# A change to a kernel

A Trainium2 kernel in raw Bass. Each change is traced through the code before it is run; then its result is given, and at the end why.

## The inputs

From the reference program:

~~~python
kernel_name = 'mk_prb_d1_jaxref_r8_89fa24'
~~~

The reference program's inputs, by name, type and shape:

~~~text
L0_attn_hidden_states: float32 [2, 1024, 512]
L0_attn_Wq: float32 [512, 4096]
L0_attn_bq: float32 [4096]
L0_attn_Wk: float32 [512, 1024]
L0_attn_bk: float32 [1024]
L0_attn_Wv: float32 [512, 1024]
L0_attn_bv: float32 [1024]
L0_attn_Wo: float32 [4096, 512]
L0_attn_bo: float32 [512]
L0_ffn_W_base: float32 [512, 512]
L0_ffn_b_base: float32 [512]
L0_ffn_W_gate: float32 [8, 512]
L0_ffn_W_thr: float32 [1, 512]
L0_ffn_b_thr: float32 [1]
L0_ffn_A: float32 [8, 16, 512]
L0_ffn_B: float32 [8, 512, 16]
~~~

## The kernel

This version passes the check below. Parts that the changes do not touch are left out, as marked.

~~~python
import concourse.bass as bass
from concourse import mybir
from contextlib import ExitStack
B, S, HID = 2, 1024, 512
H, GROUPS, D = 32, 8, 128
RH = H // GROUPS
E, R = 8, 16
P = 128
KT = HID // P
ST = S // P
CH = 512
TC = CH // P
SLOTS = TC + ST
# ... lines 14 to 20 stand in the diff
MAX_THR = 1.0 / 8.0
SCALING = 2.0
UNITS = 2 * RH + 2
PRE_UNITS = 4
def chunk_block(s):
    return (0, s) if s < TC else (1, s - TC)
# ... lines 27 to 29 left out
def score_tile(s):
    if s < 3:
        return False, TC + 1 + s
    if 7 <= s < 11:
        return True, s - 7
    if s == 11:
        return True, TC
# ... lines 37 to 43 stand in the diff
    if r == 1 and has_next and s in (5, 7):
        found.append(("vproj", 2 + s // 7))
    if r == RH - 1 and has_next and s == 10:
        found.append(("vturn", 2))
    if r >= 2 or has_prev:
        slots = OUT_SLOTS[r]
        if s in slots:
            found.append(("out", 0 if r >= 2 else -1,
                          (len(OUT_SLOTS[r - 1]) if r % 2 else 0) + slots.index(s)))
    return found
def proj_target(j):
    ahead, j = divmod(j, UNITS)
    if j < PRE_UNITS:
        return ("k", "q")[j % 2], j // 2, ahead * RH
    return "q", j % 2, (j - PRE_UNITS) // 2 + 1 + ahead * RH
def build(nc, x, wq, wk, wv, wo, bqkv, bo, wbase, bbase, wgate, bthr, badapt, tables, rinv_row, out):
# ... lines 60 to 64 left out
    with ctx:
        def sb(name, shape, dt=f32):
            return ctx.enter_context(nc.sbuf_tensor(name, shape, dt))
        def sem(name):
            return ctx.enter_context(nc.semaphore(name))
        HI, LO = 0, 1
        xnT = sb("xnT", [P, 2, KT, S], f32r)
        kT = sb("kT", [P, 2, S], f32r)
        qT = sb("qT", [P, 2, S], f32r)
        v = sb("v", [P, 2, ST, D], f32r)
        ctxT = sb("ctxT", [P, 2, RH, S], f32r)
        acc = sb("acc", [P, ST, HID])
        prob = sb("prob", [P, TC * CH + TC * S])
        probT = sb("probT", [P, LAG, 2, CH], f32r)
# ... lines 79 to 81 left out
        wv_parts = sb("wv_parts", [P, 2, KT, D], f32r)
# ... lines 83 to 86 left out
        biased = sb("biased", [P, 2, CH])
        rotated = sb("rotated", [P, 2, CH])
        crossed = sb("crossed", [P, 2, CH])
        vT = sb("vT", [P, S])
        rinv_wide = sb("rinv_wide", [P, 2, CH])
        normed = sb("normed", [P, CH])
        cos_sin = sb("cos_sin", [P, 2, S])
# ... lines 94 to 97 left out
        bias = sb("bias", [P, GROUPS * NB + 3])
        bias_now = sb("bias_now", [P, NB])
        neg_max = sb("neg_max", [P, ST])
        row_sum = sb("row_sum", [P, ST])
        rinv = sb("rinv", [P, ST])
        stats = sb("stats", [P, ST, 6])
        moments = sb("moments", [P, 6, ST])
        rstd = sb("rstd", [P, 4, ST])
# ... lines 106 to 110 left out
        def prob_tile(i):
            if i < TC:
                return prob[:, i * CH:(i + 1) * CH]
            at = TC * CH + (i - TC) * S
            return prob[:, at:at + S]
        ffn = ctxT[:, :, :, :].rearrange("p a r s -> p (a r s)")
        wb_parts = ffn[:, 0:2 * KT * HID].rearrange("p (a k n) -> p a k n", a=2, k=KT)
        at = 2 * KT * HID
        wg_parts = ffn[:, at:at + 2 * KT * NGATE].rearrange("p (a k n) -> p a k n", a=2, k=KT)
        at += 2 * KT * NGATE
        ba_parts = ffn[:, at:at + 2 * HID].rearrange("p (a n) -> p a n", a=2)
        gated_parts = v[:, :, 0, :]
        wb_raw = prob[:, 0:KT * HID].rearrange("p (k n) -> p k n", k=KT)
        at = KT * HID
        wg_raw = prob[:, at:at + KT * NGATE].rearrange("p (k n) -> p k n", k=KT)
        at += KT * NGATE
        ba_raw = prob[:, at:at + HID]
# ... lines 128 to 132 left out
        gated = vT[:, 0:2 * P].rearrange("p (a n) -> p a n", a=2)
        scores = ctx.enter_context(nc.psum_tensor("scores", [P, 4, CH], f32))
        turned = ctx.enter_context(nc.psum_tensor("turned", [P, LAG, CH], f32))
        attended = ctx.enter_context(nc.psum_tensor("attended", [P, CH], f32))
        shared = ctx.enter_context(nc.psum_tensor("shared", [P, CH], f32))
        def score_bank(i):
            if i < TC:
# ... lines 140 to 150 stand in the diff
        var_ready = sem("var_ready")
        rstd_ready = sem("rstd_ready")
        stat_step = sem("stat_step")
        sqrt_done = sem("sqrt_done")
        xn_ready = sem("xn_ready")
# ... lines 156 to 193 left out
        proj_lo = sem("proj_lo")
        v_done = sem("v_done")
        v_biased = sem("v_biased")
        v_turned = sem("v_turned")
        v_hi = sem("v_hi")
# ... lines 199 to 206 stand in the diff
            return G * (RH * SLOTS) + (r * SLOTS + s)
        def chunk_no(G, r, c):
            return G * (2 * RH) + (2 * r + c)
        def head_no(G, r):
            return G * RH + r
# ... lines 212 to 215 left out
        def out_no(G, p, t):
            return G * (2 * ST) + (p * ST + t)
        def wait_shared_bank(eng, G, unit):
            kind = unit[0]
            if kind == "proj":
                eng.wait_ge(proj_biased, unit_no(G, unit[1]) + 1)
            elif kind == "vproj":
                eng.wait_ge(v_biased, v_no(G, unit[1]) + 1)
            elif kind == "vturn":
# ... lines 225 to 240 stand in the diff
                    sp.wait_ge(wq_split, head_no(G, r) * 2)
                sp.dma_start(wq_raw[:, :, :], wq[bass.ds(g * RH + r, 1), :, :, :]
                             .rearrange("o p k d -> (o p) k d")).then_inc(wq_in, 16)
            def load_k(g, G, ahead):
                if ahead:
                    sp.wait_ge(wk_split, (G + ahead) * 2)
                sp.dma_start(wk_raw[:, :, :], wk[bass.ds(g + ahead, 1), :, :, :]
                             .rearrange("o p k d -> (o p) k d")).then_inc(wk_in, 16)
            def load_v(g, G, ahead):
                if ahead:
                    sp.wait_ge(wv_split, (G + ahead) * 2)
                sp.dma_start(wv_raw[:, :, :], wv[bass.ds(g + ahead, 1), :, :, :]
                             .rearrange("o p k d -> (o p) k d")).then_inc(wv_in, 16)
            def load_o(g, G, p, first=False):
                if not first:
# ... lines 256 to 261 stand in the diff
                sp.dma_start(rinv_row[c, :, :], rinv[:, c * TC:(c + 1) * TC]).then_inc(rinv_out, 16)
# ... lines 263 to 274 stand in the diff
                G0 = b * GROUPS
                load_k(0, G0, 0)
                load_v(0, G0, 0)
                load_q(0, G0, 0, True)
                load_q(0, G0, 1)
# ... lines 280 to 290 left out
                                load_k(g, G, 1)
                        if r == 0 or r < RH - 1 and has_next:
                            load_q(g, G, r + 3)
                group(0, G0, False, True)
                with sp.Fori(1, GROUPS - 1) as g:
# ... lines 296 to 307 stand in the diff
                zeros = zero[:, 0:1]
                for _ in raw.shape[2:]:
                    zeros = zeros.unsqueeze(2)
                pool.tensor_tensor(hi, raw, zeros.to_broadcast(list(raw.shape)), ALU.add)\
                    .then_inc(done, 1)
                pool.wait_ge(done, count + 1)
                pool.tensor_tensor(lo, raw, hi.bitcast(f32), ALU.subtract).then_inc(done, 1)
            def split_q(G, r):
# ... lines 316 to 319 left out
                split(wq_parts[:, HI, :, :], wq_parts[:, LO, :, :], wq_raw[:, :, :],
                      wq_split, head_no(G, r) * 2)
            def split_k(G, ahead):
# ... lines 323 to 325 left out
                split(wk_parts[:, HI, :, :], wk_parts[:, LO, :, :], wk_raw[:, :, :],
                      wk_split, (G + ahead) * 2)
            def split_v(G, ahead):
# ... lines 329 to 331 left out
                split(wv_parts[:, HI, :, :], wv_parts[:, LO, :, :], wv_raw[:, :, :],
                      wv_split, (G + ahead) * 2)
            def split_o(G, p, has_prev):
                pool.wait_ge(wo_in, (G * 2 + (p + 1)) * 16)
                if has_prev:
                    pool.wait_ge(out_done, out_no(G, p - 1, 0))
                split(wo_parts[:, p, HI, :, :], wo_parts[:, p, LO, :, :], wo_raw[:, :, :],
                      wo_split, (G * 2 + p) * 2)
            def rotate(G, j):
# ... lines 341 to 345 left out
                pool.tensor_tensor(rotated[:, a, :], biased[:, a, :],
                                   cos_sin[:, 0, c * CH:(c + 1) * CH], ALU.mult)\
                    .then_inc(proj_cos, 1)
            def rotated_low(G, j):
                what, c, _ = proj_target(j)
                to = (qT if what == "q" else kT)[:, :, c * CH:(c + 1) * CH]
                pool.wait_ge(proj_hi, unit_no(G, j) + 1)
                pool.tensor_tensor(to[:, LO, :], rotated[:, j % 2, :], to[:, HI, :].bitcast(f32),
                                   ALU.subtract).then_inc(proj_lo, 1)
            def ctx_low(G, r, c):
                to = ctxT[:, :, r % RH, c * CH:(c + 1) * CH]
                pool.wait_ge(ctx_hi, chunk_no(G, r, c) + 1)
                pool.tensor_tensor(to[:, LO, :], normed[:, :], to[:, HI, :].bitcast(f32),
                                   ALU.subtract).then_inc(ctx_lo, 1)
            def group(G, has_prev, has_next):
                for r in range(RH):
                    for s in range(SLOTS):
# ... lines 363 to 366 left out
                        for u in units_of(r, s - PART_LAG, has_prev, has_next):
                            if u[0] == "proj":
                                rotated_low(G, u[1])
                        for u in units_of(r, s, has_prev, has_next):
                            if u[0] == "proj":
# ... lines 372 to 377 left out
                            split_o(G, 0, has_prev)
                        if s == 10 and r == 2 and has_next:
                            split_k(G, 1)
                        if s == 2 and r == 2:
                            split_o(G, 1, has_prev)
# ... lines 383 to 397 stand in the diff
                split_q(G0, 1)
                group(G0, False, True)
                with pool.Fori(1, GROUPS - 1) as g:
# ... lines 401 to 407 stand in the diff
                return act.activation(to, source, ACT.Copy)
            def exponentials(G, r, i, first):
                n = (i + 1) * P
                c = i // TC
                act.wait_ge(max_ready, tile_no(G, r, i) + 1)
# ... lines 413 to 416 left out
                act.activation(prob_tile(i)[:, 0:n], score_bank(i)[:, 0:n], ACT.Exp,
                               bias=neg_max[:, i:i + 1], accum_out=row_sum[:, i:i + 1])\
                   .then_inc(exp_done, 1)
            def block_high(G, r, s, first):
# ... lines 421 to 424 left out
                copy(probT[:, a, HI, at:CH], turned[:, a, at:CH]).then_inc(block_hi, 1)
            def projected(G, j):
                what, _, r = proj_target(j)
                if j < PRE_UNITS:
                    column = bias[:, GROUPS * NB + (what == "k"):GROUPS * NB + 1 + (what == "k")]
                else:
                    column = bias_now[:, r - 1:r] if what == "q" else bias_now[:, RH:RH + 1]
                    act.wait_ge(bias_moved, G + 1)
                act.wait_ge(proj_done, unit_no(G, j) + 1)
# ... lines 434 to 440 stand in the diff
                to = (qT if what == "q" else kT)[:, HI, c * CH:(c + 1) * CH]
                act.wait_ge(proj_rotated, unit_no(G, j) + 1)
                if j >= PRE_UNITS:
                    i = TC - 1 if what == "q" and c == 0 else ST - 1
                    act.wait_ge(scored, tile_no(G, r - 1, i) + 1)
                copy(to, rotated[:, j % 2, :]).then_inc(proj_hi, 1)
            def v_projected(G, k):
                c = k % 2
                act.wait_ge(v_done, v_no(G, k) + 1)
# ... lines 450 to 456 stand in the diff
            def v_high(G, k, has_prev):
                u = k % 2
                act.wait_ge(v_turned, v_no(G, k) + 1)
# ... lines 460 to 466 stand in the diff
                    act.wait_ge(out_done, out_no(G, r // 2 - 1, 0))
                copy(ctxT[:, HI, r % RH, c * CH:(c + 1) * CH], normed[:, :]).then_inc(ctx_hi, 1)
            def group(G, g, has_prev, has_next):
                for r in range(RH):
                    first = not r and not has_prev
                    for s in range(SLOTS):
# ... lines 473 to 484 left out
                        for u in units_of(r, s, has_prev, has_next):
                            if u[0] == "proj":
                                projected(G, u[1])
                            if u[0] == "vproj":
                                v_projected(G, u[1])
                            if u[0] == "vturn":
                                v_high(G, u[1], has_prev)
                        for u in units_of(r, s - PART_LAG, has_prev, has_next):
                            if u[0] == "proj":
# ... lines 494 to 508 stand in the diff
                             turned[:, k % 2, :].rearrange("p (k s) -> p k s", k=KT))\
                            .then_inc(x_hi, 1)
                    if k >= 2:
                        act.wait_ge(gated_turned, T - 1)
                        if k > 2:
                            act.wait_ge(moe_done, T - 2)
                        copy(gated_parts[:, HI, :], shared[:, 0:P]).then_inc(gated_hi, 1)
                    if 1 <= k <= ST:
                        bank = scores[:, 2 + (k - 1) % 2, :]
                        act.wait_ge(gate_max, T)
                        act.activation(gate[:, 0, :], bank[:, E * R:E * R + E], ACT.Exp,
                                       bias=thr[:, 0:1], accum_out=thr[:, 1:2])\
                           .then_inc(gate_exp, 1)
# ... lines 522 to 527 stand in the diff
                projected(G0, 2)
                rotated_high(G0, 1)
                projected(G0, 3)
                rotated_high(G0, 2)
                v_projected(G0, 0)
                v_projected(G0, 1)
                rotated_high(G0, 3)
                v_high(G0, 0, False)
                move_bias(0)
                for i in range(TC + 1):
                    exponentials(G0, 0, i, True)
                group(G0, 0, False, True)
                with act.Fori(1, GROUPS - 1) as g:
# ... lines 541 to 547 stand in the diff
                dve.wait_ge(scored, tile_no(G, r, i) + 1)
                dve.reduce_max(neg_max[:, i:i + 1], score_bank(i)[:, 0:(i + 1) * P], AX.X,
                               negate=True).then_inc(max_ready, 1)
            def inverse(G, r, c, first):
                dve.wait_ge(exp_done, tile_no(G, r, TC * c + TC - 1) + 1)
                if not first:
# ... lines 554 to 556 left out
            def block_low(G, r, s):
                a, at = s % 2, block_start(s)
                dve.wait_ge(block_hi, slot_no(G, r, s) + 1)
                dve.tensor_tensor(probT[:, a, LO, at:CH], turned[:, a, at:CH],
                                  probT[:, a, HI, at:CH].bitcast(f32), ALU.subtract)\
                   .then_inc(block_lo, 1)
            def cross(G, j):
# ... lines 564 to 569 left out
                for to, of in ((0, half), (half, 0)):
                    dve.tensor_tensor(crossed[to:to + half, a, :], biased[of:of + half, a, :],
                                      cos_sin[of:of + half, 1, c * CH:(c + 1) * CH], ALU.mult)\
                       .then_inc(proj_sin, 1)
            def rotate(G, j):
                n, a = unit_no(G, j), j % 2
                dve.wait_ge(proj_cos, n + 1)
                dve.wait_ge(proj_sin, n * 2 + 2)
                dve.tensor_tensor(rotated[:, a, :], rotated[:, a, :], crossed[:, a, :], ALU.add)\
                   .then_inc(proj_rotated, 1)
            def v_low(G, k):
# ... lines 581 to 587 stand in the diff
                dve.wait_ge(block_used, slot_no(G, r, TC - 1 if c == 0 else SLOTS - 1) + 1)
                dve.wait_ge(rinv_in, (n + 1) * 16)
                if not first:
                    dve.wait_ge(ctx_lo, n)
                dve.tensor_tensor(normed[:, :].rearrange("p (t q) -> p t q", t=TC),
                                  attended[:, :].rearrange("p (t q) -> p t q", t=TC),
# ... lines 594 to 596 left out
            def add_out(G, p, t):
                dve.wait_ge(out_done, out_no(G, p, t) + 1)
                dve.wait_ge(out_added, out_no(G, p - 1, t) + 1)
                dve.tensor_tensor(acc[:, t, :], acc[:, t, :], shared[:, :], ALU.add)\
                   .then_inc(out_added, 1)
            def add_out_first(G, t):
                dve.wait_ge(out_done, out_no(G, 0, t) + 1)
                dve.tensor_tensor(acc[:, t, :], acc[:, t, :], shared[:, :], ALU.add)\
                   .then_inc(out_added, 1)
            def group(G, has_prev, has_next):
                for r in range(RH):
                    first = not r and not has_prev
                    for s in range(SLOTS):
# ... lines 610 to 616 left out
                        for u in units_of(r, s - 2, has_prev, has_next):
                            if u[0] == "proj":
# ... lines 619 to 623 left out
                        for u in units_of(r, s - 1, has_prev, has_next):
                            if u[0] == "proj":
                                cross(G, u[1])
                        for u in units_of(r, s, has_prev, has_next):
                            if u[0] == "vturn":
                                v_low(G, u[1])
                            if u[0] == "out":
                                if has_prev:
# ... lines 632 to 638 stand in the diff
               .then_inc(const_ok, 1)
            with dve.Fori(0, B) as b:
# ... lines 641 to 649 stand in the diff
                    even, odd = stats[:, four, 0:3], stats[:, four, 3:6]
                    dve.tensor_tensor(moments[:, 0, four], even[:, :, 1], odd[:, :, 1], ALU.add)
                    dve.tensor_tensor(moments[:, 1, four], even[:, :, 1], odd[:, :, 1],
                                      ALU.subtract)
                    chained(dve.tensor_tensor(moments[:, 2, four], even[:, :, 2], odd[:, :, 2],
                                              ALU.add), stat_step, b * 14 + (7 * h + 2))
                    dve.tensor_scalar(moments[:, 3, four], moments[:, 0, four], 0.5, None,
                                      ALU.mult)
                    dve.tensor_tensor(moments[:, 4, four], moments[:, 1, four],
                                      moments[:, 1, four], ALU.mult)
                    chained(dve.tensor_scalar(moments[:, 5, four], moments[:, 2, four],
                                              1.0 / HID, EPS, ALU.mult, ALU.add),
                            stat_step, b * 14 + (7 * h + 3))
                    chained(dve.scalar_tensor_tensor(rstd[:, 0, four], moments[:, 4, four], 0.25,
                                                     moments[:, 5, four], ALU.mult, ALU.add),
                            var_ready, b * 2 + (h + 1))
                    dve.wait_ge(sqrt_done, b * 2 + (h + 1))
                    chained(dve.reciprocal(rstd[:, 2, four], rstd[:, 1, four]),
                            stat_step, b * 14 + (7 * h + 4))
                    chained(dve.tensor_tensor(rstd[:, 3, four], rstd[:, 2, four],
                                              rstd[:, 2, four], ALU.mult),
                            stat_step, b * 14 + (7 * h + 5))
                    chained(dve.tensor_tensor(rstd[:, 3, four], rstd[:, 3, four],
                                              rstd[:, 0, four], ALU.mult),
                            stat_step, b * 14 + (7 * h + 6))
                    chained(dve.tensor_scalar(rstd[:, 3, four], rstd[:, 3, four], -0.5, 1.5,
                                              ALU.mult, ALU.add),
                            stat_step, b * 14 + (7 * h + 7))
                    chained(dve.tensor_tensor(rstd[:, 2, four], rstd[:, 2, four],
                                              rstd[:, 3, four], ALU.mult),
                            rstd_ready, b * 2 + (h + 1))
                def normalised(t):
                    T = b * ST + t
                    if t >= 2:
                        dve.wait_ge(x_turned, T - 1)
                    dve.tensor_scalar(xn[:, t % 2, :], acc[:, t, :], moments[:, 3, t:t + 1],
                                      rstd[:, 2, t:t + 1], ALU.subtract, ALU.mult)\
                       .then_inc(xn_ready, 1)
                def gating(t):
                    T = b * ST + t
                    bank = scores[:, 2 + t % 2, :]
# ... lines 691 to 693 left out
                    dve.reduce_max(thr[:, 0:1], bank[:, E * R:E * R + E], AX.X, negate=True)\
# ... lines 695 to 700 left out
                    step(dve.tensor_scalar(gate[:, 1, :], gate[:, 0, :], thr[:, 3:4], thr[:, 6:7],
                                           ALU.mult, ALU.subtract), 4)
# ... lines 703 to 707 left out
                    chained(dve.tensor_scalar(gate[:, 3, :], gate[:, 2, :], thr[:, 9:10], SCALING,
                                              ALU.mult, ALU.mult), weight_step, T * 2 + 2)
                    if t >= 2:
                        dve.wait_ge(gated_turned, T - 1)
                    dve.tensor_tensor(gated[:, t % 2, :].rearrange("p (e r) -> p e r", e=E),
# ... lines 713 to 719 stand in the diff
                    if k + 1 < ST:
                        normalised(k + 1)
                    if k < ST:
                        dve.wait_ge(x_hi, T + 1)
                        part = xnT[:, :, :, k * P:(k + 1) * P]
                        dve.tensor_tensor(part[:, LO, :, :],
# ... lines 726 to 731 stand in the diff
                                          gated_parts[:, HI, :].bitcast(f32), ALU.subtract)\
                           .then_inc(gated_lo, 1)
                    if 1 <= k <= ST:
# ... lines 735 to 740 stand in the diff
                        dve.wait_ge(moe_done, T - 1)
                        dve.wait_ge(bias_added, T - 1)
# ... lines 743 to 748 stand in the diff
                v_low(G0, 0)
                for i in range(TC + 1):
                    row_max(G0, 0, i)
                dve.wait_ge(ffn_added, b * ST + ST)
                group(G0, False, True)
                with dve.Fori(1, GROUPS - 1) as g:
                    group(b * GROUPS + g, True, True)
                last = G0 + (GROUPS - 1)
                group(last, True, False)
# ... lines 758 to 764 stand in the diff
                for n, (a, c) in enumerate(((HI, HI), (HI, LO), (LO, HI))):
                    mm = pe.matmul(to, lhs[a], rhs[c], start=first and n == 0,
                                   stop=last and n == 2)
                return mm
            def parts(t, *at):
                return t[(slice(None), HI, *at)], t[(slice(None), LO, *at)]
            def score(G, r, i, first):
# ... lines 772 to 780 left out
                bank = score_bank(i)
                q = parts(qT, slice(i * P, (i + 1) * P))
                n = (i + 1) * P
                for at in range(0, n, CH):
                    to = min(at + CH, n)
                    diagonal = to == n
                    mm = product(bank[:, at:to], q, parts(kT, slice(at, to)), last=not diagonal)
                    if diagonal:
                        mm = pe.matmul(bank[:, n - P:n], ident_b[:, :], mask_b[:, :],
                                       start=False, stop=True)
                mm.then_inc(scored, 1)
            def turn_block(G, r, s, first):
# ... lines 793 to 797 left out
                for i in range(block_start(s) // P, TC):
                    mm = pe.matmul(turned[:, s % 2, i * P:(i + 1) * P],
                                   prob_tile(TC * c + i)[:, j * P:(j + 1) * P], ident[:, :],
                                   is_transpose=True)
                mm.then_inc(block_turned, 1)
            def attend(G, r, s, first):
# ... lines 804 to 807 left out
                    pe.wait_ge(v_lo, v_no(G, s // (2 * TC)) + 1)
                pe.wait_ge(block_lo, slot_no(G, r, s) + 1)
                at = block_start(s)
                product(attended[:, at:CH], parts(v, j),
                        (probT[:, s % 2, HI, at:CH], probT[:, s % 2, LO, at:CH]),
# ... lines 813 to 818 stand in the diff
                else:
# ... lines 820 to 842 stand in the diff
            def project_out(G, p, t):
                pe.wait_ge(ctx_lo, chunk_no(G, 2 * p + 1, t // TC) + 1)
                pe.wait_ge(wo_split, G * 4 + (2 * p + 2))
                for h in range(2):
                    r = (2 * p + h) % RH
                    mm = product(shared[:, :], parts(ctxT, r, slice(t * P, (t + 1) * P)),
                                 (wo_parts[:, p % 2, HI, h, :], wo_parts[:, p % 2, LO, h, :]),
                                 first=h == 0, last=h == 1)
                mm.then_inc(out_done, 1)
            def unit(G, u):
                if u[0] == "proj":
                    project(G, u[1])
                elif u[0] == "vproj":
                    project_v(G, u[1])
                elif u[0] == "vturn":
# ... lines 858 to 860 left out
            def group(G, has_prev, has_next):
                previous = ("out", -2, ST - 1) if has_prev else ("vturn", 0)
# ... lines 863 to 882 left out
            with pe.Fori(0, B) as b:
                for k in range(ST + 2):
                    T = b * ST + k
                    if k < ST:
# ... lines 887 to 889 left out
                        for i in range(KT):
                            mm = pe.matmul(turned[:, k % 2, i * P:(i + 1) * P],
                                           xn[:, k % 2, i * P:(i + 1) * P], ident[:, :],
                                           is_transpose=True)
                        mm.then_inc(x_turned, 1)
                    if k >= 2:
                        pe.wait_ge(gated_ready, T - 1)
                        if k > 2:
                            pe.wait_ge(gated_lo, T - 2)
                        pe.matmul(shared[:, 0:P], gated[:, k % 2, :], ident[:, :],
                                  is_transpose=True).then_inc(gated_turned, 1)
# ... lines 901 to 907 stand in the diff
                            pe.wait_ge(gated_ready, T - 2)
                        for i in range(KT):
                            mm = product(scores[:, 2 + t % 2, 0:NGATE], parts(xnT, i, tile),
# ... lines 911 to 922 stand in the diff
                                (gated_parts[:, HI, :], gated_parts[:, LO, :]),
                                (ba_parts[:, HI, :], ba_parts[:, LO, :]),
# ... lines 925 to 938 stand in the diff
                    score(G0, 0, i, True)
                group(G0, False, True)
                with pe.Fori(1, GROUPS - 1) as g:
                    group(b * GROUPS + g, True, True)
                last = G0 + (GROUPS - 1)
                previous = group(last, True, False)
                for s in (SLOTS - 2, SLOTS - 1):
                    attend(last, RH - 1, s, False)
                for t in range(ST):
# ... lines 948 to 954 stand in the diff
    inv_freq = (1.0 / np.power(np.float32(10000.0),
                               np.arange(half, dtype=np.float32) / np.float32(half))).astype(np.float32)
    angle = (np.arange(S, dtype=np.float32)[None, :] * inv_freq[:, None]).astype(np.float32)
    scale = float(D) ** -0.25
    cos = np.cos(angle.astype(np.float64)) * scale
    sin = np.sin(angle.astype(np.float64)) * scale
    tables = np.zeros((P, 2 * S + 2 * P), np.float32)
    tables[:half, 0:S] = tables[half:, 0:S] = cos
    tables[:half, S:2 * S] = sin
    tables[half:, S:2 * S] = -sin
    tables[:, 2 * S:2 * S + P] = np.eye(P)
    tables[:, 2 * S + P:] = np.where(np.tril(np.ones((P, P), bool)), 0.0, -1e30)
    return tables
def kernel(**inputs):
# ... lines 969 to 978 left out
    for g in range(GROUPS):
        n = (g + 1) % GROUPS
        bias_rows += [bq[g * RH + 1], bq[g * RH + 2], bq[g * RH + 3], bq[n * RH], bk[n], bv[n]]
    bias_rows += [bq[0], bk[0], bv[0]]
    arrays = {
        "in_x": a["L0_attn_hidden_states"],
        "in_wq": by_rows(a["L0_attn_Wq"], H),
        "in_wk": by_rows(a["L0_attn_Wk"], GROUPS),
        "in_wv": by_rows(a["L0_attn_Wv"], GROUPS),
# ... lines 988 to 1000 left out
    args = [nc.dram_tensor(n, v.shape, f32, kind="ExternalInput").ap() for n, v in arrays.items()]
    args.append(nc.dram_tensor("rinv_row", (2, P, TC), f32, kind="Internal").ap())
    args.append(nc.dram_tensor("out", (B, S, HID), f32, kind="ExternalOutput").ap())
    build(nc, *args)
    return run_bass_kernel_spmd(nc, [arrays], core_ids=[0]).results[0]["out"]
~~~

## The check

Each version is built for the chip and then run in the instruction-level simulator with its race detector on. The run must end, and the outputs must be finite and agree with the reference within bounds. A version can fail by a data race, a semaphore race, a deadlock, NaN or inf, wrong values, a read of memory that it has not written, or a refusal by the build. The simulator fills memory that was never written with NaN and refuses most reads of bytes that still belong to an earlier tile.

## Change 1, to the kernel above

~~~diff
--- before.py
+++ after.py
@@ -14,7 +14,7 @@
 LAG = 2
 PART_LAG = 2
 PROJ_SLOTS = ((1, 3), (1, 3), (1, 3), (0, 1, 3, 5))
-OUT_SLOTS = ((0, 6, 8, 9, 10, 11), (9, 11), (0, 6, 8, 9, 10, 11), (8, 11))
+OUT_SLOTS = ((0, 4, 8, 9, 10, 11), (9, 11), (0, 4, 6, 8, 9, 11), (7, 11))
 NGATE = E * R + E + 2
 NB = RH + 2
 EPS = 1e-5
@@ -37,7 +37,7 @@
     return None
 def units_of(r, s, has_prev, has_next):
     found = []
-    if r == 0 and s == 4:
+    if r == 0 and s == 6:
         found.append(("vturn", 1))
     if (r < RH - 1 or has_next) and s in PROJ_SLOTS[r]:
         found.append(("proj", PRE_UNITS + 2 * r + PROJ_SLOTS[r].index(s)))
@@ -140,11 +140,18 @@
                 return scores[:, i, :]
             b = 2 * (i % 2)
             return scores[:, b:b + 2, :].rearrange("p b n -> p (b n)")
+        def unit_bank(kind, n):
+            if (kind, n) in (("proj", 1), ("proj", 3), ("vproj", 1)):
+                return attended[:, :]
+            return shared[:, :]
         const_in = sem("const_in")
+        table_in = sem("table_in")
+        loads_over = sem("loads_over")
         const_ok = sem("const_ok")
         zero_ok = sem("zero_ok")
         x_in = [sem(f"x_in{i}") for i in range(2)]
-        ffn_in = sem("ffn_in")
+        wb_in, wg_in, ffn_in = sem("wb_in"), sem("wg_in"), sem("ffn_in")
+        ffn_hi = sem("ffn_hi")
         ffn_split = sem("ffn_split")
         bias_ok = sem("bias_ok")
         bias_added = sem("bias_added")
@@ -199,8 +206,7 @@
         v_lo = sem("v_lo")
         out_done = sem("out_done")
         out_added = sem("out_added")
-        stored = sem("stored")
-        batch_over = sem("batch_over")
+        stored = [sem(f"stored{i}") for i in range(2)]
         def tile_no(G, r, i):
             return G * (RH * ST) + (r * ST + i)
         def slot_no(G, r, s):
@@ -225,16 +231,11 @@
                 eng.wait_ge(v_lo, v_no(G, unit[1]) + 1)
             else:
                 eng.wait_ge(out_added, out_no(G, unit[1], unit[2]) + 1)
-        def wait_batch_stored(eng, b):
-            eng.wait_ge(batch_over, b + 1)
         block = ctx.enter_context(nc.Block())
         @block.sync
         def _(sp):
-            sp.dma_start(cos_sin[:, :, :], tables[:, 0:2 * S].rearrange("p (a s) -> p a s", a=2))\
-              .then_inc(const_in, 16)
             sp.dma_start(ident[:, :], tables[:, 2 * S:2 * S + P]).then_inc(const_in, 16)
             sp.dma_start(mask[:, :], tables[:, 2 * S + P:2 * S + 2 * P]).then_inc(const_in, 16)
-            sp.dma_start(bias[:, :], bqkv).then_inc(const_in, 16)
             sp.dma_start(bthr_wide[:, :], bthr.partition_broadcast(P)).then_inc(const_in, 16)
             def load_q(g, G, r, first=False):
                 if not first:
@@ -256,6 +257,9 @@
                     sp.wait_ge(wo_split, (G * 2 + p) * 2)
                 sp.dma_start(wo_raw[:, :, :], wo[bass.ds(g * RH + 2 * p, 2), :, :]
                              .rearrange("h d n -> d h n")).then_inc(wo_in, 16)
+            def load_x(b, t):
+                sp.dma_start(acc[:, t, :], x[bass.ds(b, 1), t * P:(t + 1) * P, :]
+                             .rearrange("o p n -> (o p) n")).then_inc(x_in[t // TC], 16)
             def spread_rinv(G, r, c):
                 n = chunk_no(G, r, c)
                 sp.wait_ge(rinv_ready, n + 1)
@@ -263,12 +267,15 @@
                 sp.wait_ge(rinv_out, G * (2 * RH * 16) + (2 * r + c + 1) * 16)
                 sp.dma_start(rinv_wide[:, c, :], rinv_row[c, :, :].rearrange("p t -> (p t)")
                              .partition_broadcast(P)).then_inc(rinv_in, 16)
+            sp.sem_inc(stored[1], 1)
             with sp.Fori(0, B) as b:
-                for t in range(ST):
-                    sp.dma_start(acc[:, t, :], x[bass.ds(b, 1), t * P:(t + 1) * P, :]
-                                 .rearrange("o p n -> (o p) n")).then_inc(x_in[t // 4], 16)
-                sp.dma_start(wb_raw, wbase).then_inc(ffn_in, 16)
-                sp.dma_start(wg_raw, wgate).then_inc(ffn_in, 16)
+                for t in range(TC):
+                    load_x(b, t)
+                sp.dma_start(wg_raw, wgate).then_inc(wg_in, 16)
+                sp.dma_start(wb_raw, wbase).then_inc(wb_in, 16)
+                sp.wait_ge(stored[1], b * (TC * 16) + 1)
+                for t in range(TC, ST):
+                    load_x(b, t)
                 sp.dma_start(ba_raw, badapt).then_inc(ffn_in, 16)
                 sp.dma_start(bias_sum, bbase.partition_broadcast(P)).then_inc(ffn_in, 16)
                 sp.dma_start(bias_o, bo.partition_broadcast(P)).then_inc(ffn_in, 16)
@@ -296,12 +303,9 @@
                     group(g, b * GROUPS + g, True, True)
                 last = GROUPS - 1
                 group(last, G0 + last, True, False)
-                for t in range(ST):
-                    sp.wait_ge(out_added, b * (2 * GROUPS * ST) + ((2 * GROUPS - 1) * ST + t + 1))
-                    sp.dma_start(out[bass.ds(b, 1), t * P:(t + 1) * P, :]
-                                 .rearrange("o p n -> (o p) n"), acc[:, t, :]).then_inc(stored, 16)
-                sp.wait_ge(stored, b * (16 * ST) + 16 * ST)
-                sp.sem_inc(batch_over, 1)
+                sp.wait_ge(stored[0], b * (TC * 16) + TC * 16)
+                sp.sem_inc(loads_over, 1)
+            sp.wait_ge(stored[1], B * TC * 16 + 1)
         @block.gpsimd
         def _(pool):
             def split(hi, lo, raw, done, count):
@@ -383,15 +387,19 @@
             pool.memset(zero[:, :], 0.0).then_inc(zero_ok, 1)
             pool.wait_ge(zero_ok, 1)
             with pool.Fori(0, B) as b:
-                pool.wait_ge(ffn_in, b * (16 * 5) + 16 * 5)
-                split(wb_parts[:, HI, :, :], wb_parts[:, LO, :, :], wb_raw, ffn_split, b * 6)
-                split(wg_parts[:, HI, :, :], wg_parts[:, LO, :, :], wg_raw, ffn_split, b * 6 + 2)
-                split(ba_parts[:, HI, :], ba_parts[:, LO, :], ba_raw, ffn_split, b * 6 + 4)
+                for n, (hi, lo, raw) in enumerate((
+                        (wg_parts[:, HI, :, :], wg_parts[:, LO, :, :], wg_raw),
+                        (wb_parts[:, HI, :, :], wb_parts[:, LO, :, :], wb_raw),
+                        (ba_parts[:, HI, :], ba_parts[:, LO, :], ba_raw))):
+                    pool.wait_ge(ffn_hi, b * 3 + (n + 1))
+                    pool.tensor_tensor(lo, raw, hi.bitcast(f32), ALU.subtract)\
+                        .then_inc(ffn_split, 1)
                 pool.tensor_tensor(bias_sum, bias_sum, bias_o, ALU.add).then_inc(bias_ok, 1)
                 G0 = b * GROUPS
                 split_k(G0, 0)
                 split_q(G0, 0)
                 split_v(G0, 0)
+                pool.wait_ge(table_in, 16 * 2)
                 for j in range(PRE_UNITS):
                     rotate(G0, j)
                     rotated_low(G0, j)
@@ -401,7 +409,7 @@
                     group(b * GROUPS + g, True, True)
                 group(G0 + (GROUPS - 1), True, False)
                 ctx_low(G0 + (GROUPS - 1), RH - 1, 1)
-                wait_batch_stored(pool, b)
+                pool.wait_ge(out_done, b * (2 * GROUPS * ST) + 2 * GROUPS * ST)
         @block.scalar
         def _(act):
             def copy(to, source):
@@ -434,7 +442,7 @@
                 if j >= 2:
                     act.wait_ge(proj_cos, unit_no(G, j - 1))
                     act.wait_ge(proj_sin, unit_no(G, j - 1) * 2)
-                act.activation(biased[:, j % 2, :], shared[:, :], ACT.Identity,
+                act.activation(biased[:, j % 2, :], unit_bank("proj", j), ACT.Identity,
                                bias=column).then_inc(proj_biased, 1)
             def rotated_high(G, j):
                 what, c, r = proj_target(j)
@@ -450,7 +458,7 @@
                 if k >= 2:
                     act.wait_ge(v_turned, v_no(G, k - 2) + 1)
                 column = bias_now[:, RH + 1:RH + 2] if k >= 2 else bias[:, GROUPS * NB + 2:]
-                act.activation(vT[:, c * CH:(c + 1) * CH], shared[:, :], ACT.Identity,
+                act.activation(vT[:, c * CH:(c + 1) * CH], unit_bank("vproj", k), ACT.Identity,
                                bias=column).then_inc(v_biased, 1)
             def move_bias(g):
                 copy(bias_now[:, :], bias[:, bass.ds(g * NB, NB)]).then_inc(bias_moved, 1)
@@ -460,7 +468,7 @@
                 if k > 1 or has_prev:
                     act.wait_ge(block_used, slot_no(G, (k // 2) * RH - 1, TC + TC * u + TC - 1) + 1)
                 copy(v[:, HI, TC * u:TC * (u + 1), :].rearrange("p t d -> p (t d)"),
-                     shared[:, :]).then_inc(v_hi, 1)
+                     unit_bank("vturn", k)).then_inc(v_hi, 1)
             def ctx_high(G, r, c, has_prev):
                 act.wait_ge(ctx_normed, chunk_no(G, r, c) + 1)
                 if c == 0 and r % 2 == 0 and has_prev:
@@ -494,15 +502,26 @@
                                 rotated_high(G, u[1])
                         if r == RH - 1 and s == SLOTS - 2 and has_next:
                             move_bias(g + 1)
+            def square_root(b, h):
+                act.wait_ge(var_ready, b * 2 + (h + 1))
+                act.activation(rstd[:, 1, TC * h:TC * h + TC], rstd[:, 0, TC * h:TC * h + TC],
+                               ACT.Sqrt).then_inc(sqrt_done, 1)
+            act.wait_ge(x_in[1], TC * 16)
+            act.dma_start(cos_sin[:, :, :], tables[:, 0:2 * S].rearrange("p (a s) -> p a s", a=2))\
+               .then_inc(table_in, 16)
+            act.dma_start(bias[:, :], bqkv).then_inc(table_in, 16)
             with act.Fori(0, B) as b:
-                if True:
-                    for h in range(2):
-                        act.wait_ge(var_ready, b * 2 + (h + 1))
-                        act.activation(rstd[:, 1, 4 * h:4 * h + 4], rstd[:, 0, 4 * h:4 * h + 4],
-                                       ACT.Sqrt).then_inc(sqrt_done, 1)
-                act.wait_ge(const_in, 16 * 5)
+                act.wait_ge(wg_in, b * 16 + 16)
+                copy(wg_parts[:, HI, :, :], wg_raw).then_inc(ffn_hi, 1)
+                square_root(b, 0)
+                act.wait_ge(wb_in, b * 16 + 16)
+                copy(wb_parts[:, HI, :, :], wb_raw).then_inc(ffn_hi, 1)
                 for k in range(ST + 2):
                     T = b * ST + k
+                    if k == 1:
+                        square_root(b, 1)
+                        act.wait_ge(ffn_in, b * (16 * 3) + 16 * 3)
+                        copy(ba_parts[:, HI, :], ba_raw).then_inc(ffn_hi, 1)
                     if k < ST:
                         act.wait_ge(x_turned, T + 1)
                         copy(xnT[:, HI, :, k * P:(k + 1) * P],
@@ -522,6 +541,7 @@
                         act.activation(thr[:, 2:3], bank[:, E * R + E:E * R + E + 1], ACT.Exp,
                                        bias=neg_bthr[:, 0:1], scale=-1.0).then_inc(gate_exp, 1)
                 G0 = b * GROUPS
+                act.wait_ge(table_in, 16 * 2)
                 projected(G0, 0)
                 projected(G0, 1)
                 rotated_high(G0, 0)
@@ -541,7 +561,11 @@
                     group(b * GROUPS + g, g, True, True)
                 group(G0 + (GROUPS - 1), GROUPS - 1, True, False)
                 ctx_high(G0 + (GROUPS - 1), RH - 1, 1, True)
-                wait_batch_stored(act, b)
+                for t in range(ST):
+                    act.wait_ge(out_added, out_no(G0 + (GROUPS - 1), 1, t) + 1)
+                    act.dma_start(out[bass.ds(b, 1), t * P:(t + 1) * P, :]
+                                  .rearrange("o p n -> (o p) n"), acc[:, t, :])\
+                       .then_inc(stored[t // TC], 16)
         @block.vector
         def _(dve):
             def row_max(G, r, i):
@@ -581,7 +605,7 @@
                 u = k % 2
                 dve.wait_ge(v_hi, v_no(G, k) + 1)
                 to = v[:, :, TC * u:TC * (u + 1), :].rearrange("p a t d -> p a (t d)")
-                dve.tensor_tensor(to[:, LO, :], shared[:, :], to[:, HI, :].bitcast(f32),
+                dve.tensor_tensor(to[:, LO, :], unit_bank("vturn", k), to[:, HI, :].bitcast(f32),
                                   ALU.subtract).then_inc(v_lo, 1)
             def normalise(G, r, c, first=False):
                 n = chunk_no(G, r, c)
@@ -632,7 +656,7 @@
                                     add_out(G, u[1], u[2])
                                 else:
                                     add_out_first(G, u[2])
-            dve.wait_ge(const_in, 16 * 5)
+            dve.wait_ge(const_in, 16 * 3)
             dve.tensor_copy(ident_b[:, :], ident[:, :]).then_inc(const_ok, 1)
             dve.tensor_copy(mask_b[:, :], mask[:, :]).then_inc(const_ok, 1)
             dve.tensor_scalar(neg_bthr[:, 0:1], bthr_wide[:, :], -1.0, None, ALU.mult)\
@@ -641,9 +665,9 @@
                 def chained(instruction, done, count):
                     instruction.then_inc(done, 1)
                     dve.wait_ge(done, count)
-                for h in range(2):
-                    four = slice(4 * h, 4 * h + 4)
-                    dve.wait_ge(x_in[h], b * 64 + 64)
+                def statistics(h):
+                    four = slice(TC * h, TC * h + TC)
+                    dve.wait_ge(x_in[h], b * (TC * 16) + TC * 16)
                     for t in range(4 * h, 4 * h + 4):
                         last = dve.bn_stats(stats[:, t, :], acc[:, t, :])
                     chained(last, stat_step, b * 14 + (7 * h + 1))
@@ -713,7 +737,7 @@
                                       bank[:, 0:E * R].rearrange("p (e r) -> p e r", e=E),
                                       gate[:, 3, :].unsqueeze(2).to_broadcast([P, E, R]),
                                       ALU.mult).then_inc(gated_ready, 1)
-                dve.wait_ge(bias_ok, b + 1)
+                statistics(0)
                 normalised(0)
                 for k in range(ST + 2):
                     T = b * ST + k
@@ -726,6 +750,8 @@
                                           turned[:, k % 2, :].rearrange("p (k s) -> p k s", k=KT),
                                           part[:, HI, :, :].bitcast(f32), ALU.subtract)\
                            .then_inc(x_lo, 1)
+                    if k == 1:
+                        statistics(1)
                     if k >= 2:
                         dve.wait_ge(gated_hi, T - 1)
                         dve.tensor_tensor(gated_parts[:, LO, :], shared[:, 0:P],
@@ -735,6 +761,8 @@
                         gating(k - 1)
                     if k >= 2:
                         t = k - 2
+                        if t == 0:
+                            dve.wait_ge(bias_ok, b + 1)
                         dve.wait_ge(xn_ready, T - 1)
                         dve.tensor_tensor(acc[:, t, :], acc[:, t, :], bias_sum, ALU.add)\
                            .then_inc(bias_added, 1)
@@ -743,6 +771,7 @@
                         dve.tensor_tensor(acc[:, t, :], acc[:, t, :], scores[:, t % 2, :], ALU.add)\
                            .then_inc(ffn_added, 1)
                 G0 = b * GROUPS
+                dve.wait_ge(table_in, 16 * 2)
                 for j in range(PRE_UNITS):
                     cross(G0, j)
                     rotate(G0, j)
@@ -758,7 +787,6 @@
                 normalise(last, RH - 1, 1)
                 for t in range(ST):
                     add_out(last, 1, t)
-                wait_batch_stored(dve, b)
         @block.tensor
         def _(pe):
             def product(to, lhs, rhs, first=True, last=True):
@@ -813,6 +841,7 @@
                         first=j == 0, last=j == TC * c + TC - 1).then_inc(block_used, 1)
             def project(G, j):
                 what, c, r = proj_target(j)
+                bank = unit_bank("proj", j)
                 if what == "q":
                     pe.wait_ge(wq_split, head_no(G, r) * 2 + 2)
                     w = wq_parts
@@ -820,23 +849,25 @@
                     pe.wait_ge(wk_split, (G + r // RH) * 2 + 2)
                     w = wk_parts
                 for k in range(KT):
-                    mm = product(shared[:, :], parts(w, k),
+                    mm = product(bank, parts(w, k),
                                  parts(xnT, k, slice(c * CH, (c + 1) * CH)),
                                  first=k == 0, last=k == KT - 1)
                 mm.then_inc(proj_done, 1)
             def project_v(G, k):
                 c = k % 2
+                bank = unit_bank("vproj", k)
                 pe.wait_ge(wv_split, (G + k // 2) * 2 + 2)
                 for b in range(KT):
-                    mm = product(shared[:, :], parts(wv_parts, b),
+                    mm = product(bank, parts(wv_parts, b),
                                  parts(xnT, b, slice(c * CH, (c + 1) * CH)),
                                  first=b == 0, last=b == KT - 1)
                 mm.then_inc(v_done, 1)
             def turn_v(G, k):
                 u = k % 2
+                bank = unit_bank("vturn", k)
                 pe.wait_ge(v_biased, v_no(G, k) + 1)
                 for i in range(TC):
-                    mm = pe.matmul(shared[:, i * P:(i + 1) * P],
+                    mm = pe.matmul(bank[:, i * P:(i + 1) * P],
                                    vT[:, (TC * u + i) * P:(TC * u + i + 1) * P], ident[:, :],
                                    is_transpose=True)
                 mm.then_inc(v_turned, 1)
@@ -901,7 +932,7 @@
                     if 1 <= k <= ST:
                         t = k - 1
                         if t == 0:
-                            pe.wait_ge(ffn_split, b * 6 + 6)
+                            pe.wait_ge(ffn_split, b * 3 + 1)
                         pe.wait_ge(x_lo, T)
                         tile = slice(t * P, (t + 1) * P)
                         if t >= 2:
@@ -911,12 +942,16 @@
                                          (wg_parts[:, HI, i, :], wg_parts[:, LO, i, :]),
                                          first=i == 0, last=i == KT - 1)
                         mm.then_inc(gate_done, 1)
+                        if t == 0:
+                            pe.wait_ge(ffn_split, b * 3 + 2)
                         if t >= 2:
                             pe.wait_ge(ffn_added, T - 2)
                         for i in range(KT):
                             product(scores[:, t % 2, :], parts(xnT, i, tile),
                                     (wb_parts[:, HI, i, :], wb_parts[:, LO, i, :]),
                                     first=i == 0, last=False)
+                    if k == 2:
+                        pe.wait_ge(ffn_split, b * 3 + 3)
                     if k >= 2:
                         pe.wait_ge(gated_lo, T - 1)
                         product(scores[:, k % 2, :],
@@ -925,14 +960,13 @@
                                 first=False).then_inc(moe_done, 1)
                 G0 = b * GROUPS
                 for j in range(PRE_UNITS):
-                    if j:
-                        wait_shared_bank(pe, G0, ("proj", j - 1))
+                    if j >= 2:
+                        wait_shared_bank(pe, G0, ("proj", j - 2))
                     project(G0, j)
+                wait_shared_bank(pe, G0, ("proj", PRE_UNITS - 2))
+                project_v(G0, 0)
                 wait_shared_bank(pe, G0, ("proj", PRE_UNITS - 1))
-                project_v(G0, 0)
-                wait_shared_bank(pe, G0, ("vproj", 0))
                 project_v(G0, 1)
-                wait_shared_bank(pe, G0, ("vproj", 1))
                 turn_v(G0, 0)
                 pe.wait_ge(ffn_added, b * ST + ST)
                 for i in range(TC + 1):
@@ -948,7 +982,6 @@
                     wait_shared_bank(pe, last, previous)
                     previous = ("out", 1, t)
                     project_out(last, 1, t)
-                wait_batch_stored(pe, b)
 def position_tables():
     import numpy as np
     half = D // 2
~~~

### Trace

**Step 1, the hunks in order.**
- OUT_SLOTS is retimed, and `("vturn", 1)` moves from s=4 to s=6 of r=0.
- `unit_bank` sends proj 1, proj 3 and vproj 1 to PSUM `attended`. New semaphores are `table_in`, `loads_over`, `wb_in`, `wg_in` and `ffn_hi`; `stored` becomes a pair; `batch_over` and its waits go.
- Sync: the `cos_sin` and `bias` loads leave; `load_x` is split in halves with wg and wb between them; `sem_inc(stored[1], 1)` and waits on `stored` are added; the stores leave.
- GpSimd: only the low halves of the FFN weights remain, behind `ffn_hi`; a `table_in` wait is added; the end wait becomes `out_done`.
- Scalar: `unit_bank` reads; `square_root(b, h)`; table loads; FFN high copies; the second root and the ba copy at k == 1; the output stores.
- Vector: `const_in` falls to 48; `statistics(h)` becomes a function called before the loop and at k == 1; `bias_ok` moves to t == 0; a `table_in` wait is added.
- Tensor: `bank` replaces `shared`; `ffn_split` is waited on in three parts; the pre-unit waits lag by two.

**Step 2, retimed slots.** Does each pair of heads still place eight output tiles? Heads 0 and 1 give 6+2 and heads 2 and 3 give 6+2, with indices 0 to 5 and then 6 to 7. For r=2, t=4 sits at s=9, where `project_out` needs `ctx_lo` of head 1, chunk 1, produced early in r=2. No two units share a slot: r=0 has 0, 1, 3, 4, 6, 8 to 11, and r=3 has 0, 1, 3, 5, 7, 10, 11. The second half of `v` is first needed by attend slot 8, after vturn at s=6. The counts hold.

**Step 3, banks.** Can a group unit fall on `attended` by accident? Group proj numbers are 4 to 13 and group vproj numbers are 2 and 3, so none matches. In the pre-units, proj 2 waits for proj 0's bias, proj 3 for proj 1's, vproj 0 for proj 2's and vproj 1 for proj 3's. `turn_v(G0, 0)` waits for `v_biased` of vproj 0, the last reader of `shared`. The first attend needs `block_lo`, which follows `block_hi` on Scalar, behind its read of vproj 1. The bank use closes.

**Step 4, the stores and batch 1.** Sync reloads `acc` tiles 0 to 3 after `stored[0]` reaches 64, and tiles 4 to 7 after `stored[1]` reaches 65. The prob loads follow `stored[0]`, which follows `out_added`, hence `out_done`, hence every Tensor read of prob. The initial `sp.sem_inc(stored[1], 1)` leaves a DMA semaphore at 1 before its first DMA. The Trainium skill's DMA page asks for a dedicated semaphore that is 0 at first DMA use and waited on in multiples of 16, so this is a departure. The value 65 still requires all four stores, so no early pass follows from the arithmetic.

**Step 5, constants and FFN weights.** `const_in` now counts ident, mask and bthr, 48, and Vector waits for 48. `table_in` counts two loads, 32, and Scalar, Vector and GpSimd wait for 32 before `projected`, `cross` and `rotate`. `ffn_hi` gives three counts per batch in the order wg, wb, ba. GpSimd takes them in that order, and Tensor waits for 1, 2 and 3. `ffn_in` counts ba, bias_sum and bias_o, 48, and Scalar waits for it before the ba copy, so GpSimd's bias add follows through count 3 of `ffn_hi`.

**Step 6, the start of the loop, b=0.** Vector runs `statistics(0)`: `x_in[0]` reaches 64, `var_ready` becomes 1, and it waits for `sqrt_done` 1. Scalar waits first for `x_in[1]` at 64, which Sync serves since `stored[1]` is 1 at the wait for 1. Scalar then copies wg, runs `square_root(b, 0)` (`var_ready` 1, `sqrt_done` 1) and copies wb. Vector goes on to `normalised(0)`. At k=0 Vector issues `normalised(1)` and waits for `x_hi` 1. Tensor turns tile 0, Scalar copies it and `x_hi` becomes 1. Vector writes `x_lo`. No obstacle at k=0.

**Step 7, k=1 on Scalar.** T = 1. The first lines of the trip are `if k == 1:` and `square_root(b, 1)`, whose first line is `act.wait_ge(var_ready, b * 2 + (h + 1))`, a wait for 2. Only after it come the ba copy, `act.wait_ge(x_turned, T + 1)` and the copy with `.then_inc(x_hi, 1)` that brings `x_hi` to 2. Scalar issues in program order, so `x_hi` remains 1 until `var_ready` is 2.

**Step 8, k=1 on Vector.** Can `var_ready` become 2 without the second `x_hi`? The trip runs `normalised(2)`, whose need is `x_turned` 1, already met. Next stands `dve.wait_ge(x_hi, T + 1)`, a wait for 2, then the `x_lo` subtraction, and only then `if k == 1: statistics(1)`. The increment of `var_ready` to 2 stands inside `statistics(1)`, on the `scalar_tensor_tensor` into `rstd[:, 0, four]`. So Vector needs `x_hi` 2 before it can give `var_ready` 2.

**Step 9, another source for either count.** `var_ready` is incremented only in `statistics`, called once with 0 before the loop and once with 1 at k == 1. `x_hi` is incremented by the one copy per k, so k=0 leaves exactly 1. The lines between the Vector `for k` and the new call are all printed, as are those on Scalar from `for k` to the copy. Tensor has turned tile 1 without needing either, but that releases nobody: Scalar is not yet at its `x_turned` wait. Scalar waits for Vector and Vector for Scalar, on every schedule, in batch 0.

**Step 10, weighing.** Two waits face each other at k=1: `var_ready` 2 on Scalar ahead of `x_hi`, and `x_hi` 2 on Vector ahead of `statistics(1)`. This is certain and comes before any group, store or batch-1 reuse. The departure in the use of `stored[1]` is only a possible complaint, and its DMAs lie far beyond the stall. The forecast is a deadlock in the first batch's normalisation loop.

Verdict before the run: it deadlocks (chance of passing: 3 in 100).

### Result

The version deadlocked.

~~~text
DeadlockException: Deadlock detected!
simulate(): machine quiescent with 48 timeline(s) still parked — deadlock:
  core 0 I-1198: parked on SemWait { wait: SyncWait { sync_type: semaphore, id: 114, ant_name: Some("var_ready"), wait_mode: sem_ge_reg, wait_value: None, wait_reg: Some("Activation_tmp_1195") }, receive_overhead_ns: 8 }
  core 0 I-123: parked on SemWait { wait: SyncWait { sync_type: semaphore, id: 138, ant_name: Some("wq_split"), wait_mode: sem_ge_reg, wait_value: None, wait_reg: Some("SP_tmp_120") }, receive_overhead_ns: 0 }
  core 0 I-3208: parked on SemWait { wait: SyncWait { sync_type: semaphore, id: 120, ant_name: Some("x_hi"), wait_mode: sem_ge_reg, wait_value: None, wait_reg: Some("DVE_tmp_3205") }, receive_overhead_ns: 7 }
  core 0 I-517: parked on SemWait { wait: SyncWait { sync_type: semaphore, id: 110, ant_name: Some("ffn_hi"), wait_mode: sem_ge_reg, wait_value: None, wait_reg: Some("Pool_tmp_514") }, receive_overhead_ns: 35 }
  core 0 I-5721: parked on SemWait { wait: SyncWait { sync_type: semaphore, id: 128, ant_name: Some("gated_ready"), wait_mode: sem_ge_reg, wait_value: None, wait_reg: Some("PE_tmp_5665") }, receive_overhead_ns: 29 }
[cut]
~~~

## Trying a fix

Steps 7 and 8 found this: Scalar's `I-1198` is parked on `var_ready`, Vector's `I-3208` on `x_hi`. A repair can let Vector reach `statistics(1)` before waiting for the second `x_hi`. Moving that call alone leaves Scalar's root ahead of its `gate_max` wait.

~~~diff
--- before.py
+++ after.py
@@ -744,4 +744,6 @@
                     if k + 1 < ST:
                         normalised(k + 1)
+                    if k == 1:
+                        statistics(1)
                     if k < ST:
                         dve.wait_ge(x_hi, T + 1)
@@ -751,6 +753,4 @@
                                           part[:, HI, :, :].bitcast(f32), ALU.subtract)\
                            .then_inc(x_lo, 1)
-                    if k == 1:
-                        statistics(1)
                     if k >= 2:
                         dve.wait_ge(gated_hi, T - 1)
~~~

Vector now gives the second `var_ready` before it asks for the second `x_hi`; Scalar answers with `sqrt_done`, does the ba copy and then the `x_hi` copy. The order of `stat_step` counts is unchanged, and tile 4 is first normalised at k=3. The main risk is a fault that the stall hid: left-out waits, reuse in batch 1, or the start of `stored[1]` at 1. Those paths appear ordered, so a pass is likely. Chance of passing: 84 in 100.

The patched version passed the check.

The patched version passes the check, so the stall is gone and no second fault showed behind it in the simulator; it was not run on a chip. The patch cures the fault. Vector's `x_lo` subtraction of tile 1 now stands behind all of `statistics(1)`. By the printed code, another repair leaves Vector as in change 1 and moves Scalar's `k == 1` block below its `x_hi` copy, still ahead of the `gate_max` wait.

## Why change 1 failed

The rule is in the code: an increment issued behind a wait cannot satisfy what that wait depends on. Before the change, both halves' statistics on Vector and both roots on Scalar stood ahead of the `k` loops, so no `x_hi` wait lay between a root and its input. The Trainium skill's PSUM page calls the ScalarE and VectorE queues strict FIFO, so a chip would hang too (not run).

The trace in hindsight. Steps 7 and 8 decided it, and step 9 rightly ruled out another source for either count.

The patched version passes, and the patch leaves the rest of the change alone. In the simulator this settles in favour of the change the retimed slots of step 2, the banks of step 3 and the counts of step 5. The doubt of step 4, `sp.sem_inc(stored[1], 1)` on a DMA semaphore before its first DMA, is untouched by the patch, so the passing version has it. The simulator accepts it; the DMA page's rule of 0 at first use remains, and on a chip it is not run.

To carry over. When work is moved into a software-pipelined loop on two engines, write down for that trip each engine's waits and increments in program order, and check that neither engine's wait needs an increment the other issues only after its own wait for an increment that the first issues only after that wait. Such a cycle can also run through more than two engines, so follow each wait to the engine that issues its increment.
